# A change to a kernel

A Trainium2 kernel in raw Bass. Each change is traced through the code before it is run; then its result is given, and at the end why.

## The inputs

From the reference program:

~~~python
kernel_name = 'mk_hybrid_d1_jaxref_r8_ef65d2'
~~~

The reference program's inputs, by name, type and shape:

~~~text
L0_attn_a_x: float32 [4, 512, 128]
L0_attn_a_w_qkv: float32 [128, 384]
L0_attn_a_b_qkv: float32 [384]
L0_attn_a_w_proj: float32 [128, 128]
L0_attn_a_b_proj: float32 [128]
L0_attn_b_Wq: float32 [128, 128]
L0_attn_b_bq: float32 [128]
L0_attn_b_Wd: float32 [128, 32]
L0_attn_b_bd: float32 [32]
L0_attn_b_Wu: float32 [32, 256]
L0_attn_b_bu: float32 [256]
L0_attn_b_Wo: float32 [128, 128]
L0_attn_b_bo: float32 [128]
L0_ffn_wqkv: float32 [2, 128, 1536]
L0_ffn_q_scale: float32 [2, 64]
L0_ffn_k_scale: float32 [2, 64]
L0_ffn_wo: float32 [2, 512, 128]
L0_ffn_ln_g: float32 [2, 128]
L0_ffn_ln_b: float32 [2, 128]
L0_ffn_w1: float32 [2, 128, 682]
L0_ffn_b1: float32 [2, 682]
L0_ffn_w2: float32 [2, 341, 128]
L0_ffn_b2: float32 [2, 128]
~~~

## The kernel

This version passes the check below. Parts that the changes do not touch are left out, as marked.

~~~python
from contextlib import ExitStack
import numpy as np
import concourse.bass as bass
from concourse import mybir
F32 = mybir.dt.float32
F32R = mybir.dt.float32r
BF16 = mybir.dt.bfloat16
ACT = mybir.ActivationFunctionType
ALU = mybir.AluOpType
AX_X = mybir.AxisListType.X
P = 128
T = 512
NB = 2
BANKS = 8
HA, DA = 16, 8
# ... lines 16 to 19 left out
HW, DW, WIN = 8, 64, 64
PAIRS = HW // 2
SPAN = P + WIN
HID = 341
HID_BLOCKS = [(0, 128), (128, 128), (256, HID - 256)]
MASKED = -1e30
# ... lines 26 to 32 stand in the diff
    CONST[_name] = (_at, _at + _w)
    _at += _w
# ... lines 35 to 39 left out
def constants():
    c = np.zeros((P, CONST_COLS), np.float32)
    def col(name):
        a, b = CONST[name]
        return c[:, a:b]
# ... lines 45 to 47 left out
    half = np.arange(0, DW, 2, dtype=np.float32)
# ... lines 49 to 52 left out
    scale = base[None, :] ** ((t - T // 2) / np.float32(WIN // 2))[:, None]
    freqs, scale = (np.concatenate([a, a], -1).T for a in (freqs, scale))
    cos, sin = np.cos(freqs), np.sin(freqs)
# ... lines 56 to 71 stand in the diff
        b[8 * i, CONSTB_COLS + DW * i:CONSTB_COLS + DW * i + DW] = 1
    b[:, 0:P] = np.eye(P)
# ... lines 74 to 90 left out
    def close(self):
        numbers = sorted(x.num for x in self.held.values())
        start = 0
        for i in range(1, len(numbers) + 1):
            if i == len(numbers) or numbers[i] != numbers[i - 1] + 1:
                self.nc.gpsimd.sem_clear(range(numbers[start], numbers[i - 1] + 1))
                start = i
        self.nc.all_engine_barrier(sem_only=True)
        self.ctx.close()
def build(nc, a, out):
    x_d = a["L0_attn_a_x"]
    B = x_d.shape[0]
    with ExitStack() as top:
        def sb(name, shape, dt=F32, ctx=top):
            return ctx.enter_context(nc.sbuf_tensor(name, shape, dt))
        psum = top.enter_context(nc.psum_tensor("psum", [P, BANKS, T], F32))
# ... lines 107 to 109 left out
        X = sb("X", [P, NB, T])
        Y = sb("Y", [P, NB, T])
        H = sb("H", [P, NB, T])
        eps = sb("eps", [P, 1])
        wa = sb("wa", [P, 3 * P])
        wpa = sb("wpa", [P, P])
        bqk = sb("bqk", [P, 3])
# ... lines 117 to 119 left out
        wd_b = sb("wd_b", [P, 32])
# ... lines 121 to 125 left out
        wo = sb("wo", [P, PAIRS, P])
        w1 = sb("w1", [P, 2 * HID])
        w2 = sb("w2", [P, 3, P])
        b1 = sb("b1", [P, 6])
        vecs = sb("vecs", [P, 3])
        qks = sb("qks", [P, 4])
        def cst(name, lo=0, n=None):
            s, e = CONST[name]
            return const[:, s + lo:e if n is None else s + lo + n]
# ... lines 135 to 137 left out
        ident, mean_w = cst("ident"), cst("mean")
# ... lines 139 to 181 left out
        parts_d = nc.dram_tensor("parts", [NB, 2, HA, 3, DA, T], BF16).ap()
# ... lines 183 to 187 left out
        block = nc.Block()
        with block:
            @block.vector
            def _(dve):
                nc.vector.memset(minus[:, :], -1.0).then_inc(s("minus"), 1)
                dve.wait_ge(s("tables"), 16)
                nc.vector.tensor_copy(constb[:, :], constb_f[:, 0:CONSTB_COLS]).then_inc(s("tables_cast"), 1)
                nc.vector.tensor_copy(spread_w[:, :], constb_f[:, CONSTB_COLS:]).then_inc(s("tables_cast"), 1)
# ... lines 196 to 212 left out
            def _(pool):
                nc.gpsimd.memset(eps[:, :], LN_EPS).then_inc(s("eps"), 1)
                pool.wait_ge(s("eps"), 1)
# ... lines 216 to 218 left out
        g.psum, g.X, g.Y, g.H, g.eps, g.cst = psum, X, Y, H, eps, cst
        g.cstb, g.ident, g.mean_w, g.x_d, g.wa, g.wpa = cstb, ident, mean_w, x_d, wa, wpa
        g.bqk, g.bpa, g.wq_b, g.bq_b, g.wd_b, g.bd_b = bqk, bpa, wq_b, bq_b, wd_b, bd_b
        g.wu_b, g.wo_b, g.bo_b, g.wqkv, g.wo, g.w1 = wu_b, wo_b, bo_b, wqkv, wo, w1
        g.w2, g.b1, g.vecs, g.qks, g.load_layer = w2, b1, vecs, qks, load_layer
# ... lines 224 to 238 left out
def attention_a(nc, a, g, pair):
    psum, X, Y, eps, cst, ident, mean_w = g.psum, g.X, g.Y, g.eps, g.cst, g.ident, g.mean_w
    wa, wpa, bqk, bpa, x_d, parts_d = g.wa, g.wpa, g.bqk, g.bpa, g.x_d, g.parts_d
    with ExitStack() as ctx:
        def sb(name, shape, dt=F32):
            return ctx.enter_context(nc.sbuf_tensor(name, shape, dt))
# ... lines 245 to 247 left out
        OC = sb("OC", [P, NB, 4, T])
        with ExitStack() as prep:
            def sp_(name, shape, dt=F32):
# ... lines 251 to 259 stand in the diff
            s = Phase(nc, "a1")
            block = nc.Block()
            with block:
# ... lines 263 to 290 left out
                def _(pool):
                    for i, stack in enumerate((QS, KS)):
                        rows = stack[64:P, :, :, :].rearrange("p n h t -> p (n h t)").bitcast(F32)
                        nc.gpsimd.memset(rows, 0.0).then_inc(s("stacks_zero"), 1)
                        pool.wait_ge(s("stacks_zero"), i + 1)
                    for n in range(NB):
                        nc.gpsimd.memset(VA[:, n, :, :, :], 0.0).then_inc(s("v_zero"), 1)
                        pool.wait_ge(s("v_zero"), n + 1)
                    for n in range(NB):
                        nc.gpsimd.memset(VA[:, n, :, :, DA:DA + 1], 1.0).then_inc(s("v_ones"), 1)
                    pool.wait_ge(s("v_ones"), NB)
                @block.tensor
                def _(pe):
                    for n in range(NB):
                        pe.wait_ge(s(f"x_loaded{n}"), 16)
# ... lines 306 to 321 stand in the diff
                        for t in range(4):
                            last = nc.tensor.matmul(psum[:, 4 * n + 3, P * t:P * t + P], XC[:, n, P * t:P * t + P],
                                                    wa[:, 2 * P:3 * P], start=True, stop=True)
                        last.then_inc(s("v"), 1)
                @block.scalar
# ... lines 327 to 340 stand in the diff
                            nc.scalar.activation(QF[:, n, w, :], psum[:, 4 * n + w, :], ACT.Identity,
                                                 bias=bqk[:, w:w + 1]).then_inc(s("qk_biased"), 1)
                        act.wait_ge(s("v"), n + 1)
                        act.wait_ge(s("v_ones"), NB)
                        nc.scalar.activation(VA[:, n, :, :, 0:DA],
                                             psum[:, 4 * n + 3, :].rearrange("p (t h d) -> p t h d", t=4, d=DA),
# ... lines 347 to 362 stand in the diff
                            dve.wait_ge(s("qk_biased"), i + 1)
                            nc.vector.tensor_copy(PRT[:, n, w, 0, :], QF[:, n, w, :]).then_inc(s("hi"), 1)
                            dve.wait_ge(s("hi"), i + 1)
                            nc.vector.tensor_tensor(R1[:, n, w, :], QF[:, n, w, :], PRT[:, n, w, 0, :],
                                                    ALU.subtract).then_inc(s("rest"), 1)
# ... lines 368 to 373 left out
        with ExitStack() as main:
# ... lines 375 to 381 left out
            SLOT = [(2, 3), (4, 5)]
            O_BANK = 6
# ... lines 384 to 392 left out
            def bank(*use):
                return (0, 1, 7)[at[use] % 3]
# ... lines 395 to 400 left out
                    def take(*use):
                        if at[use] >= 3:
                            kind, i = ring[at[use] - 3]
                            pe.wait_ge(s("maxed" if kind == "tile" else "row_made"), i + 1)
                        return bank(*use)
# ... lines 406 to 463 left out
                def _(dve):
                    nc.vector.memset(psum[:, O_BANK, :], 0.0).then_inc(s("o_zeroed"), 1)
                    for u in range(UNITS):
                        for k in range(8):
                            i = 8 * u + k
                            dve.wait_ge(s("scored"), i + 1)
                            if u >= 4 and k == 0:
                                dve.wait_ge(s("turned"), u - 3)
                            nc.vector.tensor_reduce(M[:, u % 4, k // 4, k % 4:k % 4 + 1],
                                                    psum[:, bank("tile", i), :], AX_X, ALU.max)\
                              .then_inc(s("maxed"), 1)
                @block.sync
                def _(sp):
                    pieces = g.layer_attention_weights(0) + g.attention_b_weights()
                    todo = list(pieces)
                    for u in range(UNITS):
                        n, h = where(u)
                        sp.wait_ge(s("row_made"), u + 1)
                        for j in range(2):
                            sp.dma_start(QS[GUARD_ROW:GUARD_ROW + 1, n, h + j, :], MROW[j:j + 1, u % 4, :])\
                              .then_inc(s(f"row_in{u % 4}"), 16)
                        for dst, src in todo[:3]:
                            sp.dma_start(dst, src).then_inc(s("weights"), 16)
                        todo = todo[3:]
                    assert not todo
                    sp.wait_ge(s("weights"), 16 * len(pieces))
# ... lines 490 to 518 left out
            s.close()
# ... lines 520 to 542 stand in the diff
                          .then_inc(s("projected"), 1)
# ... lines 544 to 604 stand in the diff
    plan = each("project", 0, range(6)) + [("ssq", 0, 0)] + each("project", 0, (6, 7)) + [("ssq", 0, 1)]
    plan += each("value", 0, range(4)) + [("norm", 0)] + each("project", 1, (0, 1))
    plan += each("spread", 0, (0, 1)) + [("project", 1, 2), ("scores", 0), ("spread", 0, 2)]
# ... lines 608 to 611 left out
    plan += each("value", 1, range(4)) + [("spread", 1, 0), ("by_key", 3), ("spread", 1, 1), ("scores", 4),
                                          ("sums", 2), ("divide", 2)]
# ... lines 614 to 621 stand in the diff
    psum, Y, H, eps, cst, cstb = g.psum, g.Y, g.H, g.eps, g.cst, g.cstb
    wqkv, wo, w1, w2, b1, vecs, qks = g.wqkv, g.wo, g.w1, g.w2, g.b1, g.vecs, g.qks
    BLOCKS = 2 * PAIRS
    SQUARES = 6
    plan = feed_forward_schedule()
    order = []
    for stage, *i in plan:
        if stage == "project":
# ... lines 630 to 636 stand in the diff
        elif stage in ("scores", "by_key"):
            order += [(stage, *i, j, half) for j in range(2) for half in range(2)]
# ... lines 639 to 643 left out
    def bank(*use):
        return at[use] % BANKS
    def last_read(use):
        kind, *i = use
        if kind in ("main", "rot"):
# ... lines 649 to 653 left out
        if kind in ("scores", "by_key"):
            return "maxed" if kind == "scores" else "exped", 4 * i[0] + 2 * i[1] + i[2] + 1
# ... lines 656 to 662 stand in the diff
        WR = sb("WR", [P, 2 * T])
        QZ = sb("QZ", [P, NB, HW, T])
        QB = sb("QB", [P, NB, HW, T], BF16)
        K = sb("K", [P, NB, PAIRS, T])
        KB = sb("KB", [P, NB, PAIRS, WIN + T], BF16)
        V = sb("V", [P, NB, 4, T])
        O = sb("O", [P, NB, PAIRS, T])
        SQ = sb("SQ", [P, SQUARES, T])
# ... lines 671 to 673 left out
        MIX = sb("MIX", [P, 2, 2, T])
# ... lines 675 to 686 stand in the diff
        s = Phase(nc, f"f{call}")
        block = nc.Block()
        with block:
            @block.sync
            def _(sp):
                loads = g.load_layer(sp, layer, s("weights"))
                assert loads == g.LATE_WEIGHTS
                sp.wait_ge(s("value"), 4 * NB)
                sp.wait_ge(s("swapped"), 1)
                sp.wait_ge(s("rotated"), BLOCKS * NB)
                pieces = g.layer_attention_weights(1 - layer)
                for dst, src in pieces:
                    sp.dma_start(dst, src).then_inc(s("next_layer"), 16)
                sp.wait_ge(s("next_layer"), 16 * len(pieces))
# ... lines 701 to 727 left out
            def _(pe):
                def take(*use):
                    i = at[use]
                    if i >= BANKS:
                        name, value = last_read(order[i - BANKS])
                        pe.wait_ge(s(name), value)
                    return psum[:, i % BANKS, :]
# ... lines 735 to 754 left out
                                last = nc.tensor.matmul(dst[32 * c:32 * c + 32, :], cst("head_sum", 32 * w, 32),
                                                        SQ[:, b % SQUARES, :], start=(w == 0), stop=(w == 1))
                    last.then_inc(s("ssq"), 1)
                def value(n, t):
                    nc.tensor.matmul(take("value", n, t), H[:, n, P * t:P * t + P], wqkv[:, 2 * T:3 * T],
                                     start=True, stop=True).then_inc(s("value"), 1)
# ... lines 761 to 778 left out
                                last = nc.tensor.matmul(part, cstb("ident"), cstb("mask_q" if tile else "mask_first"),
                                                        start=False, stop=True)
# ... lines 781 to 795 left out
                                nc.tensor.matmul(part, cstb("ident"), cstb("mask_k", 0, width),
                                                 start=False, stop=False)
# ... lines 798 to 801 left out
                def sums(i):
                    n, c = i // PAIRS, i % PAIRS
                    pe.wait_ge(s("exped"), 4 * i + 4)
                    for kind in ("den", "num"):
                        dst = take(kind, i)
                        for tile in range(4):
# ... lines 808 to 814 stand in the diff
                                    start=(tile == 0), stop=(tile == 3), skip_group_check=True)
                        last.then_inc(s(kind), 1)
                for stage, *i in plan:
# ... lines 818 to 840 left out
                    elif stage == "mean":
                        n = i[0]
                        pe.wait_ge(s("shifted"), n + 1)
                        nc.tensor.matmul(take("mean", n), g.mean_w, H[:, n, :], start=True, stop=True)\
                          .then_inc(s("mean"), 1)
# ... lines 846 to 853 stand in the diff
                        pe.wait_ge(s("ln_done"), n + 1)
                        for kind, first in (("gate", HID), ("up", 0)):
                            nc.tensor.matmul(take(kind, n, blk)[0:w, :], w1[:, first + lo:first + lo + w],
                                             H[:, n, :], start=True, stop=True).then_inc(s(kind), 1)
# ... lines 858 to 866 left out
            def _(act):
                for stage, *i in plan:
# ... lines 869 to 899 left out
                    elif stage == "sums":
# ... lines 901 to 907 left out
                        nc.scalar.activation(RD[:, i % 2, :], RD[:, i % 2, :], ACT.Exp, scale=-1.0)\
                          .then_inc(s("den_recip"), 1)
                    elif stage == "mean":
                        n = i[0]
                        act.wait_ge(s("ln_centered"), n + 1)
                        nc.scalar.activation(ln_squared(n), centered(n), ACT.Square).then_inc(s("ln_squared"), 1)
# ... lines 914 to 920 stand in the diff
                    elif stage == "w1":
# ... lines 922 to 928 left out
            def _(dve):
# ... lines 930 to 992 left out
                    nc.vector.tensor_tensor(O[:, n, c, :], psum[:, bank("den", i), :], RD[:, i % 2, :],
                                            ALU.mult).then_inc(s("den_refined"), 1)
# ... lines 995 to 1000 left out
                    nc.vector.tensor_tensor(O[:, n, c, :], psum[:, bank("num", i), :], RD[:, i % 2, :],
                                            ALU.mult).then_inc(s("o_ready"), 1)
                for stage, *i in plan:
# ... lines 1004 to 1016 left out
                        nc.vector.tensor_tensor(Y[:, n, :], Y[:, n, :], psum[:, bank("wo", n), :], ALU.subtract)\
# ... lines 1018 to 1020 left out
                    elif stage == "mean":
                        n = i[0]
# ... lines 1023 to 1037 stand in the diff
                    elif stage == "w1":
                        n, blk = i
# ... lines 1040 to 1046 left out
                    elif stage == "w2":
                        n = i[0]
                        dve.wait_ge(s("w2"), n + 1)
                        nc.vector.scalar_tensor_tensor(out=Y[:, n, :], in0=psum[:, bank("w2", n), :],
                                                       scalar=vecs[:, 2:3], in1=Y[:, n, :],
                                                       op0=ALU.add, op1=ALU.add).then_inc(s("y_new"), 1)
                        dve.wait_ge(s("y_new"), n + 1)
# ... lines 1054 to 1060 stand in the diff
        first = ln_buffers(lambda name, *rest: sb("1" + name, *rest))
        second = ln_buffers(lambda name, *rest: sb("2" + name, *rest))
        Q = sb("Q", [P, NB, T])
        NEG = sb("NEG", [P, NB, T])
        E = sb("E", [P, NB, T])
        LAT = sb("LAT", [33, NB, T])
# ... lines 1067 to 1077 stand in the diff
            def _(pool):
# ... lines 1079 to 1095 stand in the diff
                    for t in range(4):
                        last = nc.tensor.matmul(psum[:, 4 * n + 2 + t // 2, 256 * (t % 2):256 * (t % 2) + 256],
                                                LAT[:, n, P * t:P * t + P], g.wu_b[:, :], start=True, stop=True)
                        if t % 2:
                            last.then_inc(s("kv"), 1)
                for n in range(NB):
                    pe.wait_ge(s("k_ready"), 2 * n + 2)
# ... lines 1103 to 1121 stand in the diff
                for n in range(NB):
                    act.wait_ge(s("latent"), n + 1)
                    nc.scalar.activation(LAT[0:32, n, :], psum[0:32, 4 * n + 1, :], ACT.Identity,
                                         bias=g.bd_b[:, 0:1]).then_inc(s("latent_ready"), 1)
                for n in range(NB):
                    act.wait_ge(s("q_neg"), n + 1)
                    nc.scalar.activation(E[:, n, :], NEG[:, n, :], ACT.Exp).then_inc(s("q_exp"), 1)
                for n in range(NB):
# ... lines 1130 to 1153 stand in the diff
                for n in range(NB):
# ... lines 1155 to 1206 stand in the diff
    psum, X, Y = g.psum, g.X, g.Y
# ... lines 1208 to 1210 left out
        block = nc.Block()
        with block:
            @block.vector
            def _(dve):
                for n in range(NB):
                    nc.vector.tensor_tensor(X[:, n, :], X[:, n, :], Y[:, n, :], ALU.add).then_inc(s("x_new"), 1)
            @block.tensor
            def _(pe):
                for n in range(NB):
                    pe.wait_ge(s("x_new"), n + 1)
                    for t in range(4):
                        last = nc.tensor.transpose(psum[:, n, P * t:P * t + P], X[:, n, P * t:P * t + P], g.ident)
                    last.then_inc(s("turned"), 1)
            @block.scalar
            def _(act):
                for n in range(NB):
                    act.wait_ge(s("turned"), n + 1)
                    nc.scalar.activation(OUT[:, n, :, :].rearrange("p t d -> p (t d)"), psum[:, n, :], ACT.Copy)\
                      .then_inc(s("copied"), 1)
            @block.sync
            def _(sp):
                for n in range(NB):
                    sp.wait_ge(s("copied"), n + 1)
                    dst = out[bass.ds(pair * NB + n, 1)].rearrange("a (t p) d -> p (a t) d", p=P)
                    sp.dma_start(dst, OUT[:, n, :, :]).then_inc(s("stored"), 16)
                sp.wait_ge(s("stored"), 16 * NB)
# ... lines 1237 to 1252 left out
~~~

## The check

Each version is built for the chip and then run in the instruction-level simulator with its race detector on. The run must end, and the outputs must be finite and agree with the reference within bounds. A version can fail by a data race, a semaphore race, a deadlock, NaN or inf, wrong values, a read of memory that it has not written, or a refusal by the build. The simulator fills memory that was never written with NaN and refuses most reads of bytes that still belong to an earlier tile.

## Change 1, to the kernel above

~~~diff
--- before.py
+++ after.py
@@ -26,7 +26,7 @@
 LN_EPS = 1e-5
 EXP_AND_LN = "natural_log_exp_and_others"
 _WIDTHS = [("ident", P), ("mean", P), ("cosq", T), ("sinq", T), ("cosk", T), ("sink", T),
-           ("pick_num", 4 * P), ("pick_den", 4 * P), ("head_sum", 64), ("block8", 2 * P), ("ones", DW)]
+           ("head_sum", 64), ("block8", P + HA), ("ones", P)]
 CONST = {}
 _at = 0
 for _name, _w in _WIDTHS:
@@ -56,16 +56,10 @@
     sin = sin * np.where(np.arange(DW) < DW // 2, -1, 1)[:, None]
     for name, table in (("cosq", cos * scale), ("sinq", sin * scale), ("cosk", cos / scale), ("sink", sin / scale)):
         col(name)[:] = np.concatenate([table, table], 0)
-    for g in range(4):
-        for j in range(4):
-            for d in range(DA):
-                out = g * P + DA * (4 * g + j) + d
-                col("pick_num")[32 * j + d, out] = 1
-                col("pick_den")[32 * j + DA, out] = 1
     col("head_sum")[:] = np.concatenate([(r[:, None] // DW + 2 * w) == (np.arange(32)[None, :] // 8)
                                          for w in range(2)], 1)
-    same = (r[:, None] // DA) == (r[None, :] // DA)
-    col("block8")[:] = np.concatenate([same, same], 1)
+    col("block8")[:] = np.concatenate([(r[:, None] // DA) == (r[None, :] // DA),
+                                       (r[:, None] // DA) == np.arange(HA)[None, :]], 1)
     col("ones")[:] = 1
     b = np.zeros((P, CONSTB_COLS + SPREAD_COLS), np.float32)
     for i in range(16):
@@ -251,9 +245,7 @@
                 return prep.enter_context(nc.sbuf_tensor(name, shape, dt))
             XT = sp_("XT", [P, NB, 4, P])
             XC = sp_("XC", [P, NB, T])
-            SQ = sp_("SQ", [P, NB, T])
-            SD = sp_("SD", [P, NB, T])
-            RS = sp_("RS", [P, NB, T])
+            bufs = ln_buffers(sp_)
             QF = sp_("QF", [P, NB, 2, T])
             PRT = sp_("PRT", [P, NB, 2, 3, T], BF16)
             R1 = sp_("R1", [P, NB, 2, T])
@@ -306,16 +298,9 @@
                         for t in range(4):
                             last = nc.tensor.transpose(psum[:, 4 * n, P * t:P * t + P], XT[:, n, t, :], ident)
                         last.then_inc(s("x_turned"), 1)
-                    for n in range(NB):
-                        pe.wait_ge(s("x_copied"), n + 1)
-                        nc.tensor.matmul(psum[:, 4 * n + 1, :], mean_w, X[:, n, :], start=True, stop=True)\
-                          .then_inc(s("ln_mean"), 1)
-                    for n in range(NB):
-                        pe.wait_ge(s("ln_squared"), n + 1)
-                        nc.tensor.matmul(psum[:, 4 * n + 2, :], mean_w, SQ[:, n, :], start=True, stop=True)\
-                          .then_inc(s("ln_var"), 1)
-                    for n in range(NB):
-                        pe.wait_ge(s("ln_done"), n + 1)
+                    norm_pe(nc, pe, s, g, bufs)
+                    for n in range(NB):
+                        pe.wait_ge(s("y_new"), n + 1)
                         for w in range(2):
                             nc.tensor.matmul(psum[:, 4 * n + w, :], wa[:, P * w:P * w + P], XC[:, n, :],
                                              start=True, stop=True).then_inc(s("qk"), 1)
@@ -327,14 +312,8 @@
                 def _(act):
                     for n in range(NB):
                         act.wait_ge(s("x_turned"), n + 1)
-                        nc.scalar.activation(X[:, n, :], psum[:, 4 * n, :], ACT.Copy).then_inc(s("x_copied"), 1)
-                    for n in range(NB):
-                        act.wait_ge(s("ln_centered"), n + 1)
-                        nc.scalar.activation(SQ[:, n, :], XC[:, n, :], ACT.Square).then_inc(s("ln_squared"), 1)
-                    for n in range(NB):
-                        act.wait_ge(s("ln_var"), n + 1)
-                        nc.scalar.activation(SD[:, n, :], psum[:, 4 * n + 2, :], ACT.Sqrt, bias=eps[:, 0:1])\
-                          .then_inc(s("ln_sd"), 1)
+                        nc.scalar.activation(X[:, n, :], psum[:, 4 * n, :], ACT.Copy).then_inc(s("x_new"), 1)
+                    norm_act(nc, act, s, g, bufs)
                     for n in range(NB):
                         for w in range(2):
                             act.wait_ge(s("qk"), 2 * n + w + 1)
@@ -347,16 +326,7 @@
                                              ACT.Copy).then_inc(s("v_copied"), 1)
                 @block.vector
                 def _(dve):
-                    for n in range(NB):
-                        dve.wait_ge(s("ln_mean"), n + 1)
-                        nc.vector.tensor_tensor(XC[:, n, :], X[:, n, :], psum[:, 4 * n + 1, :], ALU.subtract)\
-                          .then_inc(s("ln_centered"), 1)
-                    for n in range(NB):
-                        dve.wait_ge(s("ln_sd"), n + 1)
-                        nc.vector.reciprocal(RS[:, n, :], SD[:, n, :]).then_inc(s("ln_recip"), 1)
-                        dve.wait_ge(s("ln_recip"), n + 1)
-                        nc.vector.tensor_tensor(XC[:, n, :], XC[:, n, :], RS[:, n, :], ALU.mult)\
-                          .then_inc(s("ln_done"), 1)
+                    norm_dve(nc, dve, s, g, bufs, XC)
                     for n in range(NB):
                         for w in range(2):
                             i = 2 * n + w
@@ -520,23 +490,27 @@
         with ExitStack() as tail:
             def st(name, shape, dt=F32):
                 return tail.enter_context(nc.sbuf_tensor(name, shape, dt))
-            RD = st("RD", [P, NB, T])
+            RD = st("RD", [P, NB, 4, HA])
+            OT = st("OT", [P, NB, 4, HA, DA])
             ON = st("ON", [P, NB, T])
-            bufs = ln_buffers(st)
+            bufs = ln_buffers(lambda name, *rest: st("tail_" + name, *rest))
             s = Phase(nc, "a3")
             block = nc.Block()
             with block:
                 @block.tensor
                 def _(pe):
                     for n in range(NB):
-                        for quad in range(4):
-                            nc.tensor.matmul(psum[:, 4 * n, :], cst("pick_den", P * quad, P), OC[:, n, quad, :],
-                                             start=(quad == 0), stop=(quad == 3))\
-                              .then_inc(s("den"), 1)
-                        for quad in range(4):
-                            nc.tensor.matmul(psum[:, 4 * n + 1, :], cst("pick_num", P * quad, P), OC[:, n, quad, :],
-                                             start=(quad == 0), stop=(quad == 3))\
-                              .then_inc(s("num"), 1)
+                        for t in range(4):
+                            for quad in range(4):
+                                last = nc.tensor.transpose(psum[:, 4 * n + t, P * quad:P * quad + P],
+                                                           OC[:, n, quad, P * t:P * t + P], ident)
+                        last.then_inc(s("by_token"), 1)
+                    for n in range(NB):
+                        pe.wait_ge(s("o_div"), n + 1)
+                        for t in range(4):
+                            last = nc.tensor.transpose(psum[:, 4 * n, P * t:P * t + P],
+                                                       OT[:, n, t, :, :].rearrange("p h d -> p (h d)"), ident)
+                        last.then_inc(s("by_feature"), 1)
                     for n in range(NB):
                         pe.wait_ge(s("o_ready"), n + 1)
                         nc.tensor.matmul(psum[:, 4 * n + 2, :], wpa[:, :], ON[:, n, :], start=True, stop=True)\
@@ -544,61 +518,81 @@
                     norm_pe(nc, pe, s, g, bufs)
                 @block.scalar
                 def _(act):
+                    for n in range(NB):
+                        act.wait_ge(s("by_feature"), n + 1)
+                        nc.scalar.activation(ON[:, n, :], psum[:, 4 * n, :], ACT.Identity, bias=bqk[:, 2:3])\
+                          .then_inc(s("o_ready"), 1)
                     norm_act(nc, act, s, g, bufs)
                 @block.vector
                 def _(dve):
                     for n in range(NB):
-                        dve.wait_ge(s("den"), 4 * n + 4)
-                        nc.vector.reciprocal(RD[:, n, :], psum[:, 4 * n, :]).then_inc(s("rden"), 1)
-                        dve.wait_ge(s("num"), 4 * n + 4)
+                        dve.wait_ge(s("by_token"), n + 1)
+                        heads = psum[:, 4 * n:4 * n + 4, :].rearrange("p t (h c) -> p t h c", c=32)
+                        nc.vector.reciprocal(RD[:, n, :, :], heads[:, :, :, DA]).then_inc(s("rden"), 1)
                         dve.wait_ge(s("rden"), n + 1)
-                        nc.vector.tensor_tensor(ON[:, n, :], psum[:, 4 * n + 1, :], RD[:, n, :], ALU.mult)\
+                        nc.vector.tensor_tensor(OT[:, n, :, :, :], heads[:, :, :, 0:DA],
+                                                RD[:, n, :, :, None].to_broadcast([P, 4, HA, DA]), ALU.mult)\
                           .then_inc(s("o_div"), 1)
-                        dve.wait_ge(s("o_div"), n + 1)
-                        nc.vector.tensor_scalar(ON[:, n, :], ON[:, n, :], bqk[:, 2:3], None, ALU.add)\
-                          .then_inc(s("o_ready"), 1)
                     for n in range(NB):
                         dve.wait_ge(s("projected"), n + 1)
                         nc.vector.scalar_tensor_tensor(out=X[:, n, :], in0=psum[:, 4 * n + 2, :],
                                                        scalar=bpa[:, 0:1], in1=X[:, n, :],
                                                        op0=ALU.add, op1=ALU.add).then_inc(s("x_new"), 1)
-                    norm_dve(nc, dve, s, g, bufs)
+                    norm_dve(nc, dve, s, g, bufs, Y)
                     for n in range(NB):
                         dve.wait_ge(s("y_new"), n + 1)
                         shift_dve(nc, s, g, n)
             s.close()
 def ln_buffers(alloc):
-    return {k: alloc("ln_" + k, [P, NB, T]) for k in ("centered", "squared", "sd", "recip")}
-def norm_pe(nc, pe, s, g, b):
+    b = {k: alloc("ln_" + k, [P, NB, T]) for k in ("centered", "squared")}
+    b["recip"] = alloc("ln_recip", [P, NB, 4])
+    b["diag"] = alloc("ln_diag", [P, NB, 4, P])
+    return b
+def variance_pe(nc, out, squared, mean_w):
+    for t in range(4):
+        last = nc.tensor.matmul(out[:, t:t + 1], squared[:, P * t:P * t + P], mean_w[:, 0:1], start=True, stop=True)
+    return last
+def diagonals(nc, g, out, recip):
+    return nc.vector.tensor_tensor(out, g.ident[:, None, :].to_broadcast([P, 4, P]),
+                                   recip[:, :, None].to_broadcast([P, 4, P]), ALU.mult)
+def norm_pe(nc, pe, s, g, b, tag=""):
     psum, X, mean_w = g.psum, g.X, g.mean_w
     for n in range(NB):
-        pe.wait_ge(s("x_new"), n + 1)
-        nc.tensor.matmul(psum[:, 4 * n, :], mean_w, X[:, n, :], start=True, stop=True).then_inc(s("ln_mean"), 1)
+        pe.wait_ge(s(tag + "x_new"), n + 1)
+        nc.tensor.matmul(psum[:, 4 * n, :], mean_w, X[:, n, :], start=True, stop=True)\
+          .then_inc(s(tag + "ln_mean"), 1)
     for n in range(NB):
-        pe.wait_ge(s("ln_squared"), n + 1)
-        nc.tensor.matmul(psum[:, 4 * n + 3, :], mean_w, b["squared"][:, n, :], start=True, stop=True)\
-          .then_inc(s("ln_var"), 1)
-def norm_act(nc, act, s, g, b):
+        pe.wait_ge(s(tag + "ln_squared"), n + 1)
+        variance_pe(nc, psum[:, 4 * n + 3, :], b["squared"][:, n, :], mean_w).then_inc(s(tag + "ln_var"), 1)
+    for n in range(NB):
+        pe.wait_ge(s(tag + "ln_diag"), n + 1)
+        nc.tensor.matmul(psum[:, 4 * n, :], g.cst("ones"), b["diag"][:, n, :, :].rearrange("p t c -> p (t c)"),
+                         start=True, stop=True).then_inc(s(tag + "ln_spread"), 1)
+def norm_act(nc, act, s, g, b, tag=""):
     psum, eps = g.psum, g.eps
     for n in range(NB):
-        act.wait_ge(s("ln_centered"), n + 1)
-        nc.scalar.activation(b["squared"][:, n, :], b["centered"][:, n, :], ACT.Square).then_inc(s("ln_squared"), 1)
+        act.wait_ge(s(tag + "ln_centered"), n + 1)
+        nc.scalar.activation(b["squared"][:, n, :], b["centered"][:, n, :], ACT.Square)\
+          .then_inc(s(tag + "ln_squared"), 1)
     for n in range(NB):
-        act.wait_ge(s("ln_var"), n + 1)
-        nc.scalar.activation(b["sd"][:, n, :], psum[:, 4 * n + 3, :], ACT.Sqrt, bias=eps[:, 0:1])\
-          .then_inc(s("ln_sd"), 1)
-def norm_dve(nc, dve, s, g, b):
-    psum, X, Y = g.psum, g.X, g.Y
+        act.wait_ge(s(tag + "ln_var"), n + 1)
+        nc.scalar.activation(b["recip"][:, n, :], psum[:, 4 * n + 3, 0:4], ACT.Sqrt, bias=eps[:, 0:1])\
+          .then_inc(s(tag + "ln_sd"), 1)
+def norm_dve(nc, dve, s, g, b, dst, tag=""):
+    psum, X = g.psum, g.X
     for n in range(NB):
-        dve.wait_ge(s("ln_mean"), n + 1)
+        dve.wait_ge(s(tag + "ln_mean"), n + 1)
         nc.vector.tensor_tensor(b["centered"][:, n, :], X[:, n, :], psum[:, 4 * n, :], ALU.subtract)\
-          .then_inc(s("ln_centered"), 1)
+          .then_inc(s(tag + "ln_centered"), 1)
     for n in range(NB):
-        dve.wait_ge(s("ln_sd"), n + 1)
-        nc.vector.reciprocal(b["recip"][:, n, :], b["sd"][:, n, :]).then_inc(s("ln_recip"), 1)
-        dve.wait_ge(s("ln_recip"), n + 1)
-        nc.vector.tensor_tensor(Y[:, n, :], b["centered"][:, n, :], b["recip"][:, n, :], ALU.mult)\
-          .then_inc(s("y_new"), 1)
+        dve.wait_ge(s(tag + "ln_sd"), n + 1)
+        nc.vector.reciprocal(b["recip"][:, n, :], b["recip"][:, n, :]).then_inc(s(tag + "ln_recip"), 1)
+        dve.wait_ge(s(tag + "ln_recip"), n + 1)
+        diagonals(nc, g, b["diag"][:, n, :, :], b["recip"][:, n, :]).then_inc(s(tag + "ln_diag"), 1)
+    for n in range(NB):
+        dve.wait_ge(s(tag + "ln_spread"), n + 1)
+        nc.vector.tensor_tensor(dst[:, n, :], b["centered"][:, n, :], psum[:, 4 * n, :], ALU.mult)\
+          .then_inc(s(tag + "y_new"), 1)
 def feed_forward_schedule():
     def each(stage, n, items):
         return [(stage, n, i) for i in items]
@@ -614,8 +608,8 @@
     plan += [("scores", 5), ("spread", 1, 2), ("by_key", 4), ("sums", 3), ("divide", 3)]
     plan += [("scores", 6), ("spread", 1, 3), ("by_key", 5), ("wo", 0), ("sums", 4), ("divide", 4)]
     plan += [("scores", 7), ("mean", 0), ("by_key", 6), ("sums", 5), ("var", 0), ("divide", 5)]
-    plan += [("by_key", 7), ("scale", 0), ("sums", 6), ("divide", 6), ("sums", 7)] + each("w1", 0, (0, 1))
-    plan += [("divide", 7), ("wo", 1), ("w1", 0, 2), ("mean", 1), ("w2", 0), ("var", 1), ("scale", 1)]
+    plan += [("by_key", 7), ("deviation", 0), ("sums", 6), ("divide", 6), ("sums", 7)] + each("w1", 0, (0, 1))
+    plan += [("divide", 7), ("wo", 1), ("w1", 0, 2), ("mean", 1), ("w2", 0), ("var", 1), ("deviation", 1)]
     plan += each("w1", 1, range(3)) + [("w2", 1)]
     return plan
 def feed_forward(nc, g, layer, call):
@@ -630,7 +624,7 @@
             order += [("main", *i), ("rot", *i)]
         elif stage == "ssq" and i[1] == 0:
             order += [("ssq", i[0])]
-        elif stage in ("value", "wo", "mean", "var", "w2"):
+        elif stage in ("value", "wo", "mean", "var", "deviation", "w2"):
             order += [(stage, *i)]
         elif stage == "spread":
             order += [("spread", i[0], 2 * i[1] + w) for w in range(2)]
@@ -656,7 +650,7 @@
         if kind in ("gate", "up"):
             return "hidden", 3 * i[0] + i[1] + 1
         return {"ssq": "sd", "den": "den_refined", "num": "o_ready", "wo": "y_mid", "mean": "ln_centered",
-                "var": "ln_sd", "w2": "y_new"}[kind], i[0] + 1
+                "var": "ln_sd", "deviation": "ln_scaled", "w2": "y_new"}[kind], i[0] + 1
     with ExitStack() as ctx:
         def sb(name, shape, dt=F32):
             return ctx.enter_context(nc.sbuf_tensor(f"f{call}_{name}", shape, dt))
@@ -675,12 +669,13 @@
         PT = sb("PT", [P, 4, 4 * SPAN])
         M = sb("M", [P, 4, 4])
         D = sb("D", [P, 4, 4, P], BF16)
+        LR = sb("LR", [P, NB, 4])
         RD = sb("RD", [P, 2, T])
         def centered(n):
             return K[:, n, 0, :]
         def ln_squared(n):
             return K[:, n, 1, :]
-        def ln_sd(n):
+        def ln_diag(n):
             return K[:, n, 2, :]
         def hidden(n, part, blk):
             return QZ[:, n, 3 * part + blk, :]
@@ -808,7 +803,7 @@
                             width = min(SPAN, T - P * tile)
                             for j in range(2):
                                 weights = (V[:, n, tile, DW * (2 * c + j):DW * (2 * c + j) + DW] if kind == "num"
-                                           else cst("ones"))
+                                           else cst("ones", 0, DW))
                                 last = nc.tensor.matmul(
                                     dst[DW * j:DW * j + DW, P * tile:P * tile + width], weights,
                                     PT[:, (2 * i + j) % 4, SPAN * tile:SPAN * tile + width],
@@ -846,8 +841,12 @@
                     elif stage == "var":
                         n = i[0]
                         pe.wait_ge(s("ln_squared"), n + 1)
-                        nc.tensor.matmul(take("var", n), g.mean_w, ln_squared(n), start=True, stop=True)\
-                          .then_inc(s("var"), 1)
+                        variance_pe(nc, take("var", n), ln_squared(n), g.mean_w).then_inc(s("var"), 1)
+                    elif stage == "deviation":
+                        n = i[0]
+                        pe.wait_ge(s("ln_diag"), n + 1)
+                        nc.tensor.matmul(take("deviation", n), cst("ones"), ln_diag(n), start=True, stop=True)\
+                          .then_inc(s("deviation"), 1)
                     elif stage == "w1":
                         n, blk = i
                         lo, w = HID_BLOCKS[blk]
@@ -914,7 +913,7 @@
                     elif stage == "var":
                         n = i[0]
                         act.wait_ge(s("var"), n + 1)
-                        nc.scalar.activation(ln_sd(n), psum[:, bank("var", n), :], ACT.Sqrt,
+                        nc.scalar.activation(LR[:, n, :], psum[:, bank("var", n), 0:4], ACT.Sqrt,
                                              bias=eps[:, 0:1]).then_inc(s("ln_sd"), 1)
                         if n == 0:
                             nc.scalar.preload_act_table_set(EXP_AND_LN)
@@ -1023,15 +1022,20 @@
                         dve.wait_ge(s("mean"), n + 1)
                         nc.vector.tensor_tensor(centered(n), H[:, n, :], psum[:, bank("mean", n), :], ALU.subtract)\
                           .then_inc(s("ln_centered"), 1)
-                    elif stage == "scale":
+                    elif stage == "var":
+                        n = i[0]
+                        dve.wait_ge(s("ln_sd"), n + 1)
+                        nc.vector.reciprocal(LR[:, n, :], LR[:, n, :]).then_inc(s("ln_recip"), 1)
+                        dve.wait_ge(s("ln_recip"), n + 1)
+                        diagonals(nc, g, ln_diag(n).rearrange("p (t c) -> p t c", t=4), LR[:, n, :])\
+                          .then_inc(s("ln_diag"), 1)
+                    elif stage == "deviation":
                         n = i[0]
                         dve.wait_ge(s("weights"), g.LATE_WEIGHTS)
-                        dve.wait_ge(s("ln_sd"), n + 1)
-                        nc.vector.reciprocal(ln_sd(n), ln_sd(n)).then_inc(s("ln_recip"), 1)
-                        dve.wait_ge(s("ln_recip"), n + 1)
+                        dve.wait_ge(s("deviation"), n + 1)
                         nc.vector.scalar_tensor_tensor(out=H[:, n, :], in0=centered(n), scalar=vecs[:, 0:1],
-                                                       in1=ln_sd(n), op0=ALU.mult, op1=ALU.mult)\
-                          .then_inc(s("ln_scaled"), 1)
+                                                       in1=psum[:, bank("deviation", n), :],
+                                                       op0=ALU.mult, op1=ALU.mult).then_inc(s("ln_scaled"), 1)
                         dve.wait_ge(s("ln_scaled"), n + 1)
                         nc.vector.tensor_scalar(H[:, n, :], H[:, n, :], vecs[:, 1:2], None, ALU.add)\
                           .then_inc(s("ln_done"), 1)
@@ -1054,7 +1058,7 @@
                         shift_dve(nc, s, g, n)
         s.close()
 def attention_b(nc, g):
-    psum, X, Y, cst = g.psum, g.X, g.Y, g.cst
+    psum, X, Y, cst, ident = g.psum, g.X, g.Y, g.cst, g.ident
     with ExitStack() as ctx:
         def sb(name, shape, dt=F32):
             return ctx.enter_context(nc.sbuf_tensor("b_" + name, shape, dt))
@@ -1067,11 +1071,14 @@
         KT = sb("KT", [P, NB, 4, P])
         NEGK = sb("NEGK", [P, NB, 4, P])
         EK = sb("EK", [P, NB, 4, P])
-        VT = sb("VT", [P, NB, 4, 2 * P])
-        CTX = sb("CTX", [P, NB, 2 * P])
-        DEN = sb("DEN", [P, NB, T])
+        VT = sb("VT", [P, NB, 4, P + HA])
+        CTX = sb("CTX", [P, NB, P + HA])
+        DEN = sb("DEN", [P, NB, 4, HA])
+        OT = sb("OT", [P, NB, 4, HA, DA])
         ON = sb("ON", [P, NB, T])
-        s = Phase(nc, "b1")
+        s = Phase(nc, "b")
+        def halves(n):
+            return psum[:, 4 * n + 2:4 * n + 4, :].rearrange("p b (u x) -> p (b u) x", u=2)
         block = nc.Block()
         with block:
             @block.gpsimd
@@ -1079,17 +1086,17 @@
                 for n in range(NB):
                     nc.gpsimd.memset(LAT[32:33, n, :], 1.0).then_inc(s("ones"), 1)
                     pool.wait_ge(s("ones"), 2 * n + 1)
-                    nc.gpsimd.memset(VT[:, n, :, P:2 * P], 1.0).then_inc(s("ones"), 1)
+                    nc.gpsimd.memset(VT[:, n, :, P:P + HA], 1.0).then_inc(s("ones"), 1)
                     pool.wait_ge(s("ones"), 2 * n + 2)
             @block.tensor
             def _(pe):
                 norm_pe(nc, pe, s, g, first)
                 for n in range(NB):
                     pe.wait_ge(s("y_new"), n + 1)
+                    nc.tensor.matmul(psum[0:32, 4 * n + 1, :], g.wd_b[:, :], Y[:, n, :], start=True, stop=True)\
+                      .then_inc(s("latent"), 1)
                     nc.tensor.matmul(psum[:, 4 * n, :], g.wq_b[:, :], Y[:, n, :], start=True, stop=True)\
                       .then_inc(s("q"), 1)
-                    nc.tensor.matmul(psum[0:32, 4 * n + 1, :], g.wd_b[:, :], Y[:, n, :], start=True, stop=True)\
-                      .then_inc(s("latent"), 1)
                 pe.wait_ge(s("ones"), 2 * NB)
                 for n in range(NB):
                     pe.wait_ge(s("latent_ready"), n + 1)
@@ -1103,19 +1110,26 @@
                     pe.wait_ge(s("v_ready"), 2 * n + 2)
                     pe.wait_ge(s("q_ready"), n + 1)
                     for t in range(4):
-                        last = nc.tensor.matmul(psum[:, 4 * n, 0:2 * P], KT[:, n, t, :], VT[:, n, t, :],
+                        last = nc.tensor.matmul(psum[:, 4 * n, 0:P + HA], KT[:, n, t, :], VT[:, n, t, :],
                                                 start=(t == 0), stop=(t == 3))
                     last.then_inc(s("context"), 1)
                 for n in range(NB):
                     pe.wait_ge(s("context_ready"), n + 1)
-                    nc.tensor.matmul(psum[:, 4 * n + 2, :], CTX[:, n, P:2 * P], Q[:, n, :], start=True, stop=True)\
-                      .then_inc(s("den"), 1)
-                    nc.tensor.matmul(psum[:, 4 * n + 1, :], CTX[:, n, 0:P], Q[:, n, :], start=True, stop=True)\
-                      .then_inc(s("num"), 1)
+                    for t in range(4):
+                        last = nc.tensor.matmul(halves(n)[:, t, 0:P + HA], Q[:, n, P * t:P * t + P], CTX[:, n, :],
+                                                start=True, stop=True)
+                    last.then_inc(s("by_token"), 1)
+                for n in range(NB):
+                    pe.wait_ge(s("o_div"), n + 1)
+                    for t in range(4):
+                        last = nc.tensor.transpose(psum[:, 4 * n + 1, P * t:P * t + P],
+                                                   OT[:, n, t, :, :].rearrange("p h d -> p (h d)"), ident)
+                    last.then_inc(s("by_feature"), 1)
                 for n in range(NB):
                     pe.wait_ge(s("o_ready"), n + 1)
                     nc.tensor.matmul(psum[:, 4 * n, :], g.wo_b[:, :], ON[:, n, :], start=True, stop=True)\
                       .then_inc(s("projected"), 1)
+                norm_pe(nc, pe, s, g, second, "2")
             @block.scalar
             def _(act):
                 norm_act(nc, act, s, g, first)
@@ -1130,24 +1144,29 @@
                     for half in range(2):
                         i = 2 * n + half
                         act.wait_ge(s("k_neg"), i + 1)
-                        pair_ = psum[:, 4 * n + 2 + half, :].rearrange("p (t x) -> p t x", t=2)
-                        nc.scalar.activation(VT[:, n, 2 * half:2 * half + 2, 0:P], pair_[:, :, P:2 * P],
-                                             ACT.Copy).then_inc(s("v_ready"), 1)
                         nc.scalar.activation(EK[:, n, 2 * half:2 * half + 2, :],
                                              NEGK[:, n, 2 * half:2 * half + 2, :], ACT.Exp)\
                           .then_inc(s("k_exp"), 1)
+                        nc.scalar.activation(VT[:, n, 2 * half:2 * half + 2, 0:P],
+                                             halves(n)[:, 2 * half:2 * half + 2, P:2 * P],
+                                             ACT.Copy).then_inc(s("v_ready"), 1)
+                for n in range(NB):
+                    act.wait_ge(s("by_feature"), n + 1)
+                    nc.scalar.activation(ON[:, n, :], psum[:, 4 * n + 1, :], ACT.Copy).then_inc(s("o_ready"), 1)
+                norm_act(nc, act, s, g, second, "2")
             @block.vector
             def _(dve):
                 for n in range(NB):
                     nc.vector.tensor_tensor(X[:, n, :], X[:, n, :], Y[:, n, :], ALU.add).then_inc(s("x_new"), 1)
                 dve.wait_ge(s("x_new"), NB)
-                norm_dve(nc, dve, s, g, first)
+                norm_dve(nc, dve, s, g, first, Y)
                 for n in range(NB):
                     dve.wait_ge(s("q"), n + 1)
                     nc.vector.tensor_scalar(NEG[:, n, :], psum[:, 4 * n, :], g.bq_b[:, 0:1], 0.0,
                                             ALU.add, ALU.min).then_inc(s("q_neg"), 1)
                     nc.vector.tensor_scalar(Q[:, n, :], psum[:, 4 * n, :], g.bq_b[:, 0:1], 0.0,
                                             ALU.add, ALU.max).then_inc(s("q_pos"), 1)
+                for n in range(NB):
                     dve.wait_ge(s("q_pos"), n + 1)
                     dve.wait_ge(s("q_exp"), n + 1)
                     nc.vector.tensor_tensor(Q[:, n, :], Q[:, n, :], E[:, n, :], ALU.add).then_inc(s("q_ready"), 1)
@@ -1155,52 +1174,39 @@
                     for half in range(2):
                         i = 2 * n + half
                         dve.wait_ge(s("kv"), i + 1)
-                        pair_ = psum[:, 4 * n + 2 + half, :].rearrange("p (t x) -> p t x", t=2)
-                        nc.vector.tensor_scalar(NEGK[:, n, 2 * half:2 * half + 2, :], pair_[:, :, 0:P], 0.0, None,
+                        nc.vector.tensor_scalar(NEGK[:, n, 2 * half:2 * half + 2, :],
+                                                halves(n)[:, 2 * half:2 * half + 2, 0:P], 0.0, None,
                                                 ALU.min).then_inc(s("k_neg"), 1)
+                for n in range(NB):
                     for half in range(2):
                         i = 2 * n + half
-                        pair_ = psum[:, 4 * n + 2 + half, :].rearrange("p (t x) -> p t x", t=2)
                         dve.wait_ge(s("k_exp"), i + 1)
                         nc.vector.scalar_tensor_tensor(out=KT[:, n, 2 * half:2 * half + 2, :],
-                                                       in0=pair_[:, :, 0:P], scalar=0.0,
+                                                       in0=halves(n)[:, 2 * half:2 * half + 2, 0:P], scalar=0.0,
                                                        in1=EK[:, n, 2 * half:2 * half + 2, :],
                                                        op0=ALU.max, op1=ALU.add).then_inc(s("k_ready"), 1)
                 for n in range(NB):
                     dve.wait_ge(s("context"), n + 1)
-                    nc.vector.tensor_tensor(CTX[:, n, :], psum[:, 4 * n, 0:2 * P], cst("block8"), ALU.mult)\
+                    nc.vector.tensor_tensor(CTX[:, n, :], psum[:, 4 * n, 0:P + HA], cst("block8"), ALU.mult)\
                       .then_inc(s("context_ready"), 1)
                 for n in range(NB):
-                    dve.wait_ge(s("den"), n + 1)
-                    nc.vector.tensor_scalar(DEN[:, n, :], psum[:, 4 * n + 2, :], 1e-6, None, ALU.add)\
+                    dve.wait_ge(s("by_token"), n + 1)
+                    nc.vector.tensor_scalar(DEN[:, n, :, :], halves(n)[:, :, P:P + HA], 1e-6, None, ALU.add)\
                       .then_inc(s("den_ready"), 1)
                     dve.wait_ge(s("den_ready"), n + 1)
-                    nc.vector.reciprocal(DEN[:, n, :], DEN[:, n, :]).then_inc(s("den_recip"), 1)
+                    nc.vector.reciprocal(DEN[:, n, :, :], DEN[:, n, :, :]).then_inc(s("den_recip"), 1)
                     dve.wait_ge(s("den_recip"), n + 1)
-                    dve.wait_ge(s("num"), n + 1)
-                    nc.vector.tensor_tensor(ON[:, n, :], psum[:, 4 * n + 1, :], DEN[:, n, :], ALU.mult)\
-                      .then_inc(s("o_ready"), 1)
+                    nc.vector.tensor_tensor(OT[:, n, :, :, :],
+                                            halves(n)[:, :, 0:P].rearrange("p t (h d) -> p t h d", d=DA),
+                                            DEN[:, n, :, :, None].to_broadcast([P, 4, HA, DA]), ALU.mult)\
+                      .then_inc(s("o_div"), 1)
                 for n in range(NB):
                     dve.wait_ge(s("projected"), n + 1)
                     nc.vector.scalar_tensor_tensor(out=X[:, n, :], in0=psum[:, 4 * n, :], scalar=g.bo_b[:, 0:1],
-                                                   in1=X[:, n, :], op0=ALU.add, op1=ALU.add).then_inc(s("x_out"), 1)
-        s.close()
-        s = Phase(nc, "b2")
-        block = nc.Block()
-        with block:
-            @block.tensor
-            def _(pe):
-                norm_pe(nc, pe, s, g, second)
-            @block.scalar
-            def _(act):
-                norm_act(nc, act, s, g, second)
-            @block.vector
-            def _(dve):
-                for n in range(NB):
-                    nc.vector.engine_nop().then_inc(s("x_new"), 1)
-                norm_dve(nc, dve, s, g, second)
-                for n in range(NB):
-                    dve.wait_ge(s("y_new"), n + 1)
+                                                   in1=X[:, n, :], op0=ALU.add, op1=ALU.add).then_inc(s("2x_new"), 1)
+                norm_dve(nc, dve, s, g, second, Y, "2")
+                for n in range(NB):
+                    dve.wait_ge(s("2y_new"), n + 1)
                     shift_dve(nc, s, g, n)
         s.close()
 def store(nc, g, out, pair):
~~~

### Trace

1. Hunks in order.
 - Constants: `pick_num` and `pick_den` go. `block8` becomes P+HA = 144 columns, `ones` becomes 128.
 - a1: SQ, SD, RS become `bufs`. The inline norm becomes `norm_pe`/`norm_act`/`norm_dve`, on banks 4n and 4n+3, with `x_new`, `y_new` and the `ln_*` semaphores.
 - a3: the pick matmuls become transposes into banks 4n..4n+3, a per-token divide into OT, and a transpose back into bank 4n.
 - Norm helpers: variance goes to 4 PSUM columns, `recip` is [P,NB,4], `diag` is spread by a ones matmul; a `tag` is added.
 - feed_forward: stage `deviation` replaces `scale` and takes a bank; LR is added; K[:, n, 2] holds the diagonal.
 - attention_b: narrower VT and CTX, OT, `halves`, reordered loops, phase b2 merged under tag "2".

2. Constants. `head_sum` keeps 64 columns. `block8` concatenates [128,128] and [128,16], giving 144, equal to `P + HA`. The other visible user of `ones` now asks for `cst("ones", 0, DW)`, so its weights stay 64 wide. Offsets are recomputed by the `_at` loop.

3. Is the norm algebra right? `variance_pe` has stationary squared[:, 128 tokens] and moving `mean_w[:, 0:1]`, so the output is [128 tokens, 1] in column t. Four `start=True` matmuls share a bank. The Trainium skill's PSUM page says such a start clears bits, not data, so columns 0..2 survive column 3. ACT reads exactly `0:4`, all written. diag[p,t,c] = ident[p,c]*recip[p,t]; the ones matmul gives out[m,128t+c] = recip[c,t], the factor for that token on every feature row.

4. Norm ordering. For n=0: mean into bank 0 after `x_new` 1; DVE reads it, `ln_centered` 1; ACT squares; PE writes bank 3; ACT makes recip, `ln_sd` 1; DVE inverts in place, waits `ln_recip` 1, writes diag, `ln_diag` 1; PE rewrites bank 0. The reader of the mean precedes `ln_diag` on that chain. The final multiply waits `ln_spread`. For n=1 the banks are 4 and 7. It takes one PSUM and one SBUF input, which is legal.

5. a1. ACT increments `x_new` after copying from bank 4n, so the mean matmul may overwrite that bank. DVE reads X after `ln_mean`, which follows `x_new`. qk writes banks 4n and 4n+1 after `y_new`, when the spread has been read. The v matmul reuses 4n+3; its `ln_sd` reader precedes `y_new`. Removed waits on `x_copied` and `ln_done` have these as replacements. Space: three 4096-byte buffers leave, three plus 32 bytes arrive.

6. a3 indices. Column `P*quad + 32*j + d` of the transposed bank is head 4*quad+j, since `c=32` gives 16 heads of 32 columns. Value at d<8, denominator at `DA`; this matches the old row 32j+DA. Could unused OC rows hold NaN? The old pick matmuls contracted over all 128 rows, where NaN times 0 would already be NaN; and `memset(psum[:, O_BANK, :], 0.0)` zeroes that bank. The remaining copy into OC is left out.

7. a3 banks. Back-transpose into bank 4n waits `o_div` n+1, after DVE has read 4n..4n+3. For n=0 that touches bank 0 while DVE may read banks 4..7: disjoint. ACT then fills ON with the bias, and projection uses 4n+2 after `o_ready`. The norm's bank 4n write waits `x_new`, after ACT's ON read. Bank 4n+3 was last read before `o_div`. Ordered throughout.

8. feed_forward banks. Count from den5=0: num5=1, var0=2, by_key 7=3..6, deviation0=7, den6=8, num6=9, den7=10, num7=11, gate/up blocks 0 and 1=12..15, wo1=16. deviation0 follows the last by_key 6 use, `exped` 28. den7 follows var0, `ln_sd` 1. Use 15 (`up` 0,1) follows deviation0, `ln_scaled` 1, which comes from an earlier DVE stage. Near the end, w2 1 follows var1, `ln_sd` 2. No wait needs a later stage.

9. Can DVE and PE block around deviation? DVE's `var` stage waits `ln_sd`, produced by ACT after PE's var; it writes `ln_diag`. PE reaches deviation after by_key 7, DVE's deviation waits on it, and w1 waits `ln_done`. That follows plan order. K[:, n, 2] was already the sd's place at this stage; the move to DVE is gated by ACT's `ln_sd`. LR is written before each read. The `scalar_tensor_tensor` has one PSUM tensor input, and its scalar is in SBUF.

10. attention_b shapes. `halves(n)` merges banks 4n+2, 4n+3 into four 256-column pieces. A 144-column matmul stays in one bank. Context is [128,144]; VT's 16 ones columns give key sums, masked by head; Q times CTX gives numerator and denominator by token. DEN broadcast [P,4,16,8] matches OT. Every VT column has a writer, the memset or the V copy.

11. attention_b waits. by_token overwrites the kv banks after `context_ready`, which follows `k_ready` 2n+2 and `v_ready` 2n+2. Context's write to bank 4n follows `q_ready`. The transpose into 4n+1 comes long after `latent_ready`. Projection in 4n follows CTX's read. The second norm waits `2x_new`; b2's barrier is replaced by `2ln_mean` for X, and the shift waits `2y_new`. Tagged names keep the two norms' counters apart.

12. Does the loop split deadlock? DVE does both Q halves, then waits `q_exp`; ACT needs only `latent` and `q_neg`. DVE then issues four `k_neg` before any `k_exp` wait, and ACT's i-th trip needs `k_neg` i+1. Progress holds.

13. One swap is delicate: ACT now does EK (`k_exp`) and then copies V from bank 4n+2+half. DVE's KT waits only `k_exp` and reads K columns of that same bank. Formerly the V copy preceded the exp. For i=0, both can read bank 2 together, in disjoint columns. The skill's PSUM page says concurrent ScalarE and VectorE reads of one bank and quadrant raise a collision on hardware. As data accesses, both are reads and neither changes a byte. DVE may also still be in its later `k_neg` work. No printed line orders the pair, so this remains the open risk.

14. Weighing: arithmetic, bank reuse and waits close, with no certain fault. The riskiest new access is the V copy against KT's read of the same kv bank; no line orders it, but it is read against read, and the later overwrite is closed by `pe.wait_ge(s("v_ready"), 2 * n + 2)`. The forecast is a pass, with a PSUM bank conflict as the main alternative.

Verdict before the run: it passes the check (chance of passing: 69 in 100).

### Result

The version failed with a data race.

~~~text
PsumBankConflict: PSUM bank conflict (core 0): DVE READ(psum) and the earlier Activation READ(psum) both use PSUM bank 2, partitions 0-31, and nothing orders them: the earlier instruction is Activation instruction #284 and engine DVE is only synchronized with Activation instructions through #283.
Prior Instruction I-3505 : ACT Activation out=[dt.float32@b_VT_set:[[1152, 128], [144, 2], [1, 128]]] in=[dt.float32@psum_set+1152:[[4096, 128], [256, 2], [1, 128]], 0, 1, 0] func=ActivationFunctionType.Copy  update:S[b_v_ready]++1
Current Instruction I-3569 : DVE TensorScalarPtr wait:S[b_k_exp]>=1 out=[dt.float32@b_KT_set:[[1024, 128], [1, 256]]] in=[dt.float32@psum_set+1024:[[4096, 128], [256, 2], [1, 128]], 0, dt.float32@b_EK_set:[[1024, 128], [1, 256]]] op0=AluOpType.max reverse0=False op1=AluOpType.add reverse1=False apply_transpose=False is_tensor_scalar_addr=False is_scalar_tensor_tensor=True is_tensor_tensor_scan=False negate_second_output=False  update:S[b_k_ready]++1
~~~

## Trying a fix

Step 13 found this fault. DVE I-3569 is the KT instruction, released by `S[b_k_exp]>=1`; ACT I-3505, #284, is the V copy, now behind the exp #283. Both read bank 2. KT must also wait for the V copy's own `v_ready` count, which keeps the exp first.

~~~diff
--- before.py
+++ after.py
@@ -1182,4 +1182,5 @@
                         i = 2 * n + half
                         dve.wait_ge(s("k_exp"), i + 1)
+                        dve.wait_ge(s("v_ready"), i + 1)
                         nc.vector.scalar_tensor_tensor(out=KT[:, n, 2 * half:2 * half + 2, :],
                                                        in0=halves(n)[:, 2 * half:2 * half + 2, 0:P], scalar=0.0,
~~~

The V copy of trip i makes `v_ready` i + 1, so each KT now follows the V copy of its bank. The copy itself follows `k_neg` i + 1, and all four `k_neg` come before the first KT, so no cycle arises. ACT makes the counts in order, and PE still waits for 2n + 2. The remaining risk is a later fault in this phase or in `shift_dve`, which is left out; the printed bank reuses close, so a pass is likely. Chance of passing: 87 in 100.

The patched version passed the check.

The run confirms that `dve.wait_ge(s("v_ready"), i + 1)` removes the reported conflict and that no further fault shows in this check; the patched version was not run on a chip. The patch cures the fault: KT now follows the V copy of its own trip. It gives up only the overlap of those two instructions, which share a bank, and keeps the exp first. The printed code shows no other place to mend.

## Why change 1 failed

The rule is stated by the message and by the Trainium skill's PSUM page: two engines on one bank and quadrant must be kept apart, reads against reads included. Before change 1 the V copy preceded the exp in ACT's in-order queue, so `k_exp` covered it too.

A chip can be harmed: the page reports ScalarE-read with VectorE-read in one bank raising `PSUM_COLLISION`, with mostly wrong data for colliding readers. Whether these two reads overlap in time on a chip is not run.

The trace in hindsight. Step 13 found the exact pair and even cited the rule. The error is in how it was weighed. Step 13 noted that "both are reads and neither changes a byte" and left the pair as "the open risk". Step 14 then discounted it because "it is read against read", without support: the cited rule includes reads.

Step 14 is right that `pe.wait_ge(s("v_ready"), 2 * n + 2)` closes PE's later overwrite, but that wait does nothing for DVE's read. Step 14's claim that bank reuse and waits close, "with no certain fault", does not stand: the order is missing on every schedule, whether or not the reads meet in time. The printed lines sufficed to say so, since no DVE wait on `v_ready` stood before KT. Step 12, on progress after the loop split, holds.

To carry over. When a change swaps two instructions on one engine and only the first carries the semaphore another engine waits on, check whether the second touches the same PSUM bank and quadrant as the waiter. A read against a read in disjoint columns still counts as a conflict when nothing orders the two.
